# A change to a kernel

A Trainium2 kernel in raw Bass. Each change is traced through the code before it is run; then its result is given, and at the end why.

## The inputs

From the reference program:

~~~python
kernel_name = 'mk_hybrid_d1_jaxref_r4_432eb4'
~~~

The reference program's inputs, by name, type and shape:

~~~text
L0_attn_a_x: float32 [16, 512, 256]
L0_attn_a_ln1_w: float32 [256]
L0_attn_a_ln1_b: float32 [256]
L0_attn_a_ln2_w: float32 [256]
L0_attn_a_ln2_b: float32 [256]
L0_attn_a_time_decay: float32 [256]
L0_attn_a_time_first: float32 [256]
L0_attn_a_time_mix_k: float32 [1, 1, 256]
L0_attn_a_time_mix_v: float32 [1, 1, 256]
L0_attn_a_time_mix_r: float32 [1, 1, 256]
L0_attn_a_w_key: float32 [256, 256]
L0_attn_a_w_value: float32 [256, 256]
L0_attn_a_w_recept: float32 [256, 256]
L0_attn_a_w_output: float32 [256, 256]
L0_attn_a_f_time_mix_k: float32 [1, 1, 256]
L0_attn_a_f_time_mix_r: float32 [1, 1, 256]
L0_attn_a_f_w_key: float32 [256, 1024]
L0_attn_a_f_w_recept: float32 [256, 256]
L0_attn_a_f_w_value: float32 [1024, 256]
L0_attn_b_conv_w: float32 [256, 1, 4]
L0_attn_b_conv_b: float32 [256]
L0_attn_b_W_r: float32 [256, 256]
L0_attn_b_b_r: float32 [256]
L0_attn_b_W_i: float32 [256, 256]
L0_attn_b_b_i: float32 [256]
L0_attn_b_log_a: float32 [256]
L0_attn_b_W_out: float32 [256, 256]
L0_attn_b_gamma: float32 [256]
L0_ffn_scores: float32 [1024, 8]
L0_ffn_expert_weights: float32 [1024, 2]
L0_ffn_expert_indices: int32 [1024, 2]
L0_ffn_w1: float32 [8, 256, 1024]
L0_ffn_w2: float32 [8, 1024, 256]
L0_ffn_bias: float32 [256]
~~~

## The kernel

This version passes the check below. Parts that the changes do not touch are left out, as marked.

~~~python
import concourse.bass as bass
from concourse import mybir
from collections import namedtuple
from contextlib import ExitStack
F32 = mybir.dt.float32
F32R = mybir.dt.float32r
I32 = mybir.dt.int32
ALU = mybir.AluOpType
ACT = mybir.ActivationFunctionType
B, T, D = 16, 512, 256
P = 128
DC = D // P
TC = T // P
# ... lines 14 to 64 left out
RecBufs = namedtuple("RecBufs", "xc cv cv_parts rg ig aa om hs fo")
class Steps:
    def __init__(self, sem, names, runs, unit=1):
        self.sem, self.names, self.runs, self.unit = sem, names, runs, unit
    def count(self, run, name):
        return (run * len(self.names) + self.names.index(name) + 1) * self.unit
# ... lines 71 to 75 left out
    before = sum(n - n % NT <= m < n for m in MIXED)
    return PLAIN + before if n in MIXED else n % NT - before
def landed(n, part):
    return 16 * (n + 3 * sum(m < n for m in MIXED) + (2 * part if n in MIXED else 1))
def numbered(name, n):
    return [f"{name}{k}" for k in range(n)]
# ... lines 82 to 89 left out
def set_of(p):
    return int(p in SECOND_SET)
def hat_of(p):
    return 2 if p in HAT_IN_HIDDEN else int(p == HAT_IN_MIDDLE)
def hybrid_kernel(nc, x, vecs, bias_row, gamma_row, w_key, w_value, w_recept, w_output, f_w_key, f_w_recept,
                  f_w_value, w_r_t, w_i_t, w_out_t, expert_weights, expert_indices, w1, w2, out):
    ctx = ExitStack()
    with ctx:
# ... lines 98 to 101 left out
        def steps(name, names, runs):
            return Steps(sem(name), names, runs)
# ... lines 104 to 116 left out
        kw = [sb(f"kw_{part}", [P, 3, DC, D], F32R) for part in ("hi", "lo")]
        wo = sb("wo", [P, DC, D])
        fwk = [sb(f"fwk_{part}", [P, DC, FF], F32R) for part in ("hi", "lo")]
        fwr = sb("fwr", [P, DC, D])
        fwv = sb("fwv", [P, FC, D])
        gw = [sb(f"gw_{part}", [P, 2, DC, D], F32R) for part in ("hi", "lo")]
        gwo = sb("gwo", [P, DC, D])
# ... lines 124 to 173 left out
        rec_sets = [recurrence_set(space, cv_parts1), recurrence_set(timely, cv_parts2)]
# ... lines 175 to 200 left out
        def note(rows, n):
            note_at[0] += n
            return ew[0:rows, note_at[0] - n:note_at[0]]
# ... lines 204 to 214 left out
        psum = ctx.enter_context(nc.psum_tensor("psum", [P, 8, T], F32))
        bank_t = psum[:, 0:DC, :]
        rows_t = psum[:, 0:2, :].rearrange("p a (b n) -> p (a b) n", n=D)
# ... lines 218 to 241 left out
        ln1 = steps("ln1", numbered("st", TC) + numbered("ag", TC) + ["neg", "v0", "v1"], B)
        ln2 = steps("ln2", numbered("st", TC) + numbered("ag", TC) + ["neg", "v0"], B)
        ln3 = steps("ln3", numbered("st", TC) + numbered("ag", TC) + ["neg", "v0"], B)
        hat1 = steps("hat1", ["pow"] + numbered("h", TC) + ["keep"], B)
        hat2 = steps("hat2", ["pow"] + numbered("h", TC), B)
        hat3 = steps("hat3", ["pow"] + numbered("h", TC), B)
        tr_in = steps("tr_in", ["t"], B)
        tr_mid = steps("tr_mid", ["t"], B)
        tr_rec = steps("tr_rec", ["t"], B)
        ev1 = steps("ev1", numbered("e", DC), B)
        ev2 = steps("ev2", numbered("e", DC), B)
        ev3 = steps("ev3", numbered("x", DC) + numbered("c", DC), B)
        keep_y = steps("keep_y", numbered("y", TC), B)
        bias_spread = sem("bias_spread")
        plus_bias = landings("plus_bias", ["b"], B - NB)
        plus_z = landings("plus_z", ["z"], B)
        plus_bias2 = [landings(f"plus_bias2{n}", ["b"], (B - NB) // 2) for n in range(2)]
        mix1 = steps("mix1", ["d"] + numbered("k", DC) + numbered("v", DC) + numbered("r", DC), B)
        key_hi, value_hi, recept_hi = (steps(f"{name}_hi", ["hi"], B - 1) for name in ("key", "value", "recept"))
        key_lo, value_lo, recept_lo = (steps(f"{name}_lo", ["lo"], B - 1) for name in ("key", "value", "recept"))
        kvr = steps("kvr", numbered("k", DC) + numbered("v", DC) + numbered("r", DC), B)
        kvr_out = steps("kvr_out", numbered("k", DC) + numbered("v", DC) + numbered("r", DC), B)
        tops = steps("tops", ["i"] + numbered("m", DC), B)
        weight_now = steps("weight_now", numbered("q", DC), B)
        surplus = steps("surplus", numbered("d", DC), B)
        decays_in = steps("decays_in", ["below", "in"], B)
        ahead_made = sem("ahead_made")
        betas = steps("betas", numbered("b", DC), B)
        decayed = steps("decayed", ["dv"], B)
        weighted = steps("weighted", ["gv"], B)
        alphas = steps("alphas", numbered("a", DC), B)
        numerator = steps("numerator", ["num"], B)
        denominator = steps("denominator", ["den"], B)
        mixture = steps("mixture", ["gate", "out"], B)
        weight_made = steps("weight_made", ["g"], B)
        decays_out = steps("decays_out", ["dec"], B)
        inverse_made = steps("inverse_made", ["ln", "inv"], B)
        proj = steps("proj", ["o"], B)
        zsum = steps("zsum", ["z"], B)
        mix2 = steps("mix2", ["d"] + numbered("k", DC) + numbered("r", DC), B)
        mix2_hi = steps("mix2_hi", ["hi"], B)
        mix2_lo = steps("mix2_lo", ["lo"], B)
        fk = steps("fk", numbered("f", FC), B)
        relu = steps("relu", numbered("f", FC), B)
        sq = steps("sq", numbered("f", FC), B)
        fr = steps("fr", ["f"], B)
        fr_out = steps("fr_out", ["s"], B)
        fv = steps("fv", numbered("f", FC), B)
        comb = steps("comb", ["a", "g"], B)
        summed = landings("summed", ["x"], B - 1)
        summed_last = steps("summed_last", ["x"], 1)
        conv = steps("conv", [f"c{j}{c}" for j in (2, 1, 0) for c in range(DC)], B)
        conv_hi = steps("conv_hi", ["hi"], B)
        conv_lo = steps("conv_lo", ["lo"], B)
        gates = steps("gates", numbered("r", DC) + numbered("i", DC), B)
        gates_out = steps("gates_out", numbered("r", DC) + numbered("i", DC), B)
        decays_made = steps("decays_made", numbered("a", DC), B)
        root = steps("root", ["ln", "sc"], B)
        gin = steps("gin", ["in"], B)
        gin_b = steps("gin_b", ["b"], B)
        rec_na = steps("rec_na", ["na"], B - len(SQUARES))
# ... lines 303 to 309 stand in the diff
        res = landings("res", ["o"], B - 2)
        res_last = steps("res_last", ["o14", "o15"], 1)
        last_pow = steps("last_pow", ["ln", "p"], 1)
        route = steps("route", ["idx", "expert", "one", "rank", "n", "u", "p", "uf", "two", "left", "upto", "shift", "from", "at",
                                "ends", "moved", "row", "pos", "past", "past2", "second", "late", "tab", "slot"], 1)
        route_pe = steps("route_pe", ["spread", "counts", "ends", "slots", "experts"], 1)
        masks_made = sem("masks_made")
        idx_loaded = sem("idx_loaded")
        table_zeroed = sem("table_zeroed")
        table_written = sem("table_written")
        table_loaded = sem("table_loaded")
        lnf = steps("lnf", numbered("st", NCH) + numbered("ag", NCH) + ["neg", "v0"], 2)
        experts_rstd = sem("experts_rstd")
        experts_hat = steps("experts_hat", numbered("h", NCH), 2)
        xf_stored = sem("xf_stored")
        slot_loaded = [sem(f"slot_loaded{n}") for n in range(2)]
        gathered = [sem(f"gathered{n}") for n in range(2)]
        xs_t = sem("xs_t")
        xst_ready = sem("xst_ready")
        up = steps("up", ["a", "b"], 2 * NT)
        gelu = steps("gelu", ["a", "b"], 2 * NT)
        rows_up = steps("rows_up", ["a", "b"], len(MIXED))
        turned = steps("turned", ["a", "b"], len(MIXED))
        half_down = steps("half_down", ["h"], len(MIXED))
        tiles_done = sem("tiles_done")
        y_out = sem("y_out")
        y_stored = sem("y_stored")
        picks = [sem(f"picks{c}") for c in range(NCH)]
        biased = landings("biased", numbered("b", NB), 2)
        merged = steps("merged", [f"{n}{c}" for c in range(NCH) for n in ("p", "q")], 2)
        block = ctx.enter_context(nc.Block())
        def wide(ap, n):
            return ap[:].unsqueeze(1).to_broadcast([P, n, D])
        def col(name, c):
            return vec[:, COL[name] + c:COL[name] + c + 1]
        def rows_of(b):
            return xf[:, TC * b:TC * (b + 1), :] if b < NB else rows_ring[:, (b - NB) % NX]
        def load_turn(b):
            return max(b - 2, REC_TURN[ORDER.index(b - NX)] + 1 if NB + NX <= b < B else 0)
        def without_experts(p):
            return sum(b >= NB for b in ORDER[:p + 1]) - 1
        def await_bias2(eng, p):
            n = without_experts(p)
            if ORDER[p] >= NB:
                eng.wait_ge(plus_bias2[n % 2].sem, plus_bias2[n % 2].count(n // 2, "b"))
        def await_summed(eng, b):
            if b < B - 1:
                eng.wait_ge(summed.sem, summed.count(b, "x"))
            else:
                eng.wait_ge(summed_last.sem, summed_last.count(0, "x"))
        def await_apart(eng, semaphore, value):
            eng.wait_ge(semaphore, value)
            eng.sem_inc(passed, 1)
        @block.sync
        def _(sp):
# ... lines 365 to 381 left out
            for dst, src in ((wo, w_output), (fwr, f_w_recept), (fwv, f_w_value), (gwo, w_out_t)):
# ... lines 383 to 617 left out
        def _(pool):
# ... lines 619 to 740 left out
            def scaled_input(p):
                s = rec_sets[set_of(p)]
# ... lines 743 to 748 left out
            def residual(p):
# ... lines 750 to 752 left out
                pool.dma_start(rows_of(ORDER[p]).rearrange("p c d -> p (c d)"),
                               rec_sets[set_of(p)].fo.rearrange("p c d -> p (c d)"), accum_op=ALU.add).then_inc(res.sem, 16)
# ... lines 755 to 1033 left out
        def _(act):
# ... lines 1035 to 1103 left out
                act.wait_ge(fr.sem, fr.count(b, "f"))
                await_step(act, summed, b - 1, "x")
                nc.scalar.activation(sf[:].rearrange("p c d -> p (c d)"), bank_t.rearrange("p a t -> p (a t)"),
                                     ACT.Tanh, scale=0.5).then_inc(fr_out.sem, 1)
            def conv_in(p):
                s = rec_sets[set_of(p)]
                act.wait_ge(tr_rec.sem, tr_rec.count(p, "t"))
                await_step(act, gin, previous(p, set_of), "in")
                await_step(act, gates, previous(p, set_of), "i1")
                act.wait_ge(cols_made, 4 + set_of(p))
                for c in range(DC):
                    nc.scalar.activation(s.xc[:, c, 3:T + 3], bank_t[:, c, :], ACT.Copy).then_inc(ev3.sem, 1)
                for c in range(DC):
                    nc.scalar.activation(s.cv[:, c, :], bank_t[:, c, :], ACT.Identity, bias=col("conv_b", c),
                                         scale=col("conv3", c)).then_inc(ev3.sem, 1)
            def high_of_mix(b):
                await_step(act, fk, b - 1, f"f{FC - 1}")
                act.wait_ge(mix2.sem, mix2.count(b, "k1"))
                nc.scalar.activation(xfk[0][:], xfk_whole, ACT.Copy).then_inc(mix2_hi.sem, 1)
            def high_of_conv(p):
                s = rec_sets[set_of(p)]
                await_step(act, rec, previous(p, set_of), "h1")
                await_step(act, gin_b, previous(p, set_of), "b")
                act.wait_ge(conv.sem, conv.count(p, "c01"))
                nc.scalar.activation(s.cv_parts[0], s.cv[:], ACT.Copy).then_inc(conv_hi.sem, 1)
            def decay_gates_out(p):
                s = rec_sets[set_of(p)]
                await_step(act, res, previous(p, set_of), "o")
                for c in range(DC):
                    act.wait_ge(gates.sem, gates.count(p, f"r{c}"))
                    nc.scalar.activation(s.rg[:, c, :], ring[f"gr{c}"], ACT.Tanh, bias=half_b[:, c:c + 1], scale=0.5)\
                        .then_inc(gates_out.sem, 1)
            def input_gates_out(p):
                s = rec_sets[set_of(p)]
                for c in range(DC):
                    act.wait_ge(gates.sem, gates.count(p, f"i{c}"))
                    nc.scalar.activation(s.ig[:, c, :], ring[f"gi{c}"], ACT.Tanh, bias=half_b[:, DC + c:DC + c + 1],
                                         scale=0.5).then_inc(gates_out.sem, 1)
            def decays(p):
                if p == 0:
                    act.wait_ge(log_steps, LOG_STEPS)
                s = rec_sets[set_of(p)]
                act.wait_ge(gates.sem, gates.count(p, "i1"))
                for c in range(DC):
                    act.wait_ge(gates_out.sem, gates_out.count(p, f"r{c}"))
                    nc.scalar.activation(s.aa[:, c, :], s.rg[:, c, :], ACT.Exp, bias=log_a4[:, c:c + 1],
                                         scale=log_a4[:, c:c + 1]).then_inc(decays_made.sem, 1)
                if p in SQUARES:
                    for c in range(DC):
                        nc.scalar.activation(s.om[:, c, :], s.rg[:, c, :], ACT.Exp, bias=log_a8[:, c:c + 1],
                                             scale=log_a8[:, c:c + 1]).then_inc(squares.sem, 1)
            def root_of(p):
                s = rec_sets[set_of(p)]
                act.wait_ge(rec_om.sem, rec_om.count(p, "om"))
                nc.scalar.activation(s.om[:], s.om[:], ACT.Ln, scale=-0.25).then_inc(root.sem, 1)
# ... lines 1159 to 1167 stand in the diff
                        .then_inc(sumsq.sem, 1)
            def tile_columns(n):
                act.wait_ge(xs_t, n + 1)
                if n:
                    await_step(act, up, n - 1, "b")
                nc.scalar.activation(xst[:].rearrange("p a n -> p (a n)"), bank_e[:, 0:D], ACT.Copy).then_inc(xst_ready, 1)
            def rows_of_two(n, half_no):
                await_step(act, up, n, "ab"[half_no])
                nc.scalar.activation(hid_rows[half_no][:], bank_e, ACT.Copy).then_inc(rows_up.sem, 1)
            def gelu_of(n, half_no):
                if n == NT:
                    await_step(act, tr_rec, HAT_IN_HIDDEN[-1], "t")
                if n in MIXED:
                    await_step(act, turned, MIXED.index(n), "ab"[half_no])
                else:
                    await_step(act, up, n, "ab"[half_no])
                nc.scalar.activation(hidt[:, 4 * half_no:4 * half_no + 4, :].rearrange("p j n -> p (j n)"), bank_e,
                                     ACT.Gelu).then_inc(gelu.sem, 1)
            def rows_back(n):
                t = tile_of(n)
                act.wait_ge(tiles_done, n + 1)
                if n:
                    act.wait_ge(y_stored, 16 * n)
                nc.scalar.activation(ys[:], bank_e[:, 0:D], ACT.Copy).then_inc(y_out, 1)
                act.wait_ge(y_out, n + 1)
                act.dma_start(ys_rows[t * P:(t + 1) * P, :], ys[:]).then_inc(y_stored, 16)
            def turn_first():
                split_kvr_high()
                norm_in(0)
            def turn_0():
                keys_out(0)
                values_out(0)
                decay_exps(0)
                nc.scalar.preload_act_table_set(GELU_TANH)
                receptances_out(0)
                nc.scalar.preload_act_table_set(LOG_EXP)
                weight_exp(0)
                act.wait_ge(fk_loaded, 16)
                nc.scalar.activation(fwk[0][:], fwk_whole, ACT.Copy).then_inc(split_his, 1)
                inverse(0)
                act.wait_ge(gates_loaded, 32)
                nc.scalar.activation(gw[0][:], gw_whole, ACT.Copy).then_inc(split_his, 1)
                act.wait_ge(weights_loaded, 96)
                nc.scalar.mul(wo[:], wo[:], 0.5).then_inc(split_his, 1)
                norm_in(1)
                high_of_value(1)
                high_of_key(1)
                nc.scalar.mul(fwv[:], fwv[:], 0.5).then_inc(split_his, 1)
                high_of_receptance(1)
                norm_mid(0)
                keys_out(1)
                values_out(1)
            def turn_1():
                nc.scalar.preload_act_table_set(GELU_TANH)
                receptances_out(1)
# ... lines 1223 to 2065 left out
        def _(pe):
# ... lines 2067 to 2082 left out
            def rows(dst, src, w, chunks, st, tokens=range(TC)):
                for k in tokens:
                    for c in range(chunks):
                        last = nc.tensor.matmul(dst[:, k, :], src[:, c, k * P:(k + 1) * P], w[:, c, :],
                                                start=c == 0, stop=c == chunks - 1)
                last.then_inc(st.sem, 1)
# ... lines 2089 to 2123 left out
                await_step(pe, relu, b - 2, "f7")
                for c in range(DC):
                    if c:
                        pe.wait_ge(kvr_out.sem, kvr_out.count(b, "k0"))
                    columns_of(ring[f"v{c}"], b, 1, c, xv, value_parts)
            def recept_columns(b):
                if b:
                    pe.wait_ge(recept_lo.sem, recept_lo.count(b - 1, "lo"))
                else:
                    pe.wait_ge(mix1.sem, mix1.count(b, "r1"))
                for c in range(DC):
                    await_step(pe, kvr_out, b, ("k1", "v0")[c])
                    columns_of(ring[f"r{c}"], b, 2, c, xr, recept_parts)
            def outputs(b):
                if b == 0:
                    pe.wait_ge(split_his, 3)
                    pe.wait_ge(weights_loaded, 6 * 16)
                pe.wait_ge(mixture.sem, mixture.count(b, "out"))
                rows(rows_t, mixed, wo, DC, proj)
            def channel_key(b, j, gates_between=-1):
                if j == 0:
                    if b == 0:
                        pe.wait_ge(split_los, 1)
                    pe.wait_ge(mix2_lo.sem, mix2_lo.count(b, "lo"))
                if j < 3:
                    await_step(pe, kvr_out, b + 1, ("v1", "r0", "r1")[j])
                    await_step(pe, relu, b - 1, ("f5", "f6", "f7")[j])
                elif j < 5:
                    pe.wait_ge(relu.sem, relu.count(b, f"f{j - 3}"))
                else:
                    await_step(pe, gates_out, gates_between, ("r1", "i0", "i1")[j - 5])
                    await_step(pe, relu, b, ("f3", "f4", "f2")[j - 5])
                columns_split(ring[f"f{j}"], fwk, j, xfk, fk)
            def channel_value(b, j):
                pe.wait_ge(sq.sem, sq.count(b, f"f{j}"))
                if b == 0:
                    pe.wait_ge(split_his, 4)
                if j == 0:
                    await_step(pe, comb, b - 1, "g")
                for k in range(TC):
                    last = nc.tensor.matmul(rows4[:, k, :], hid[:, j % NHID, k * P:(k + 1) * P], fwv[:, j, :],
                                            start=j == 0 and k % 2 == 0, stop=j == FC - 1, skip_group_check=True)
                last.then_inc(fv.sem, 1)
            def receptances(b):
                pe.wait_ge(mix2.sem, mix2.count(b, "r1"))
                rows(rows_t, xfr, fwr, DC, fr)
            def gate_products(p, first_freed):
                if p == 0:
                    pe.wait_ge(split_los, 2)
                pe.wait_ge(conv_lo.sem, conv_lo.count(p, "lo"))
                for n, name in enumerate("ri"):
                    for c in range(DC):
                        if (n, c) != (1, 1):
                            await_step(pe, *first_freed[2 * n + c])
                        else:
                            pe.wait_ge(gates_out.sem, gates_out.count(p, "r0"))
# ... lines 2180 to 2186 stand in the diff
                    pe.wait_ge(y_out, n)
                for c in range(DC):
                    last = nc.tensor.transpose(bank_e[:, c * P:(c + 1) * P], xs[n % 2][:, c * P:(c + 1) * P], ident[:])
                last.then_inc(xs_t, 1)
            def tile_up(n, half_no):
                if half_no == 0:
                    pe.wait_ge(xst_ready, n + 1)
                    pe.wait_ge(slot_loaded[0], landed(n, 1))
                else:
                    await_step(pe, gelu, n, "a")
                for j in range(4):
                    for c in range(DC):
                        at = (4 * half_no + j) * P
                        last = nc.tensor.matmul(bank_e[:, j * P:(j + 1) * P], ew1[:, c, at:at + P], xst[:, c, :],
                                                start=c == 0, stop=c == DC - 1)
                last.then_inc(up.sem, 1)
            def tile_down(n):
                await_step(pe, gelu, n, "b")
                pe.wait_ge(slot_loaded[1], landed(n, 1))
                for j in range(FC):
                    last = nc.tensor.matmul(bank_e[:, 0:D], hidt[:, j, :], ew2[:, j, :], start=j == 0, stop=j == FC - 1)
                last.then_inc(tiles_done, 1)
            def unit_rows(x):
                return slice(x * UNIT, (x + 1) * UNIT)
            def two_up(n, half_no):
                if half_no == 0:
                    pe.wait_ge(xst_ready, n + 1)
                else:
                    await_step(pe, rows_up, MIXED.index(n), "a")
                pe.wait_ge(slot_loaded[half_no], landed(n, 1))
                for c in range(DC):
                    for x in range(2):
                        last = nc.tensor.matmul(bank_e[unit_rows(x), :], xst[:, c, unit_rows(x)], two_w1[half_no][:, x, c, :],
                                                start=c == 0, stop=c == DC - 1)
                last.then_inc(up.sem, 1)
            def two_turn(n, half_no):
                await_step(pe, rows_up, MIXED.index(n), "b")
                if half_no:
                    await_step(pe, gelu, n, "a")
                for j in range(4):
                    last = nc.tensor.transpose(bank_e[:, j * P:(j + 1) * P], hid_rows[half_no][:, j * P:(j + 1) * P], ident[:])
                last.then_inc(turned.sem, 1)
            def two_down(n):
                await_step(pe, gelu, n, "b")
                for half_no in range(2):
                    pe.wait_ge(slot_loaded[half_no], landed(n, 2))
                    for j in range(4 * half_no, 4 * half_no + 4):
                        for x in range(2):
                            last = nc.tensor.matmul(bank_e[unit_rows(x), 0:D], hidt[:, j, unit_rows(x)],
                                                    two_w2[half_no][:, x, j % 4, :], start=j == 0, stop=j == FC - 1)
                    if half_no == 0:
                        last.then_inc(half_down.sem, 1)
                last.then_inc(tiles_done, 1)
            def routing_spread():
                pe.wait_ge(masks_made, 18)
# ... lines 2242 to 3009 left out
        def _(dve):
# ... lines 3011 to 3181 left out
            def residual_mid(b):
                dve.wait_ge(proj.sem, proj.count(b, "o"))
                dve.wait_ge(keep_y.sem, keep_y.count(b, f"y{TC - 1}"))
                nc.vector.tensor_tensor(z[:], rows_t, y[:], ALU.add).then_inc(zsum.sem, 1)
# ... lines 3186 to 3189 left out
            def gated_values(b):
                dve.wait_ge(fr_out.sem, fr_out.count(b, "s"))
                dve.wait_ge(fv.sem, fv.count(b, f"f{FC - 1}"))
                for part in (slice(0, TC // 2), slice(TC // 2, TC)):
                    nc.vector.scalar_tensor_tensor(sf[:, part, :], sf[:, part, :], 1.0, rows4[:, part, :],
# ... lines 3195 to 3204 left out
                                            rstd[n][:, col0 + c:col0 + c + 1], ALU.add, ALU.mult).then_inc(st.sem, 1)
            def rows_in():
                rows_scaled(xhat[0], rows_of(0), 0, TC, hat1, 0)
            def rows_mid(b):
                await_step(dve, tr_mid, b - 1, "t")
                await_step(dve, fr, b - 1, "f")
                rows_scaled(xhat[1], z, 1, 0, hat2, b)
            def third_stats(p):
                b = ORDER[p]
                if b < NB:
                    dve.wait_ge(merged.sem, merged.count(0, f"q{TC * (b + 1) - 1}"))
                else:
                    await_summed(dve, b)
                await_step(dve, hat3, p - 1, f"h{TC - 1}")
                norm_stats(rows_of(b), 2, ln3, p, TC)
            def taps(p):
                s = rec_sets[set_of(p)]
                dve.wait_ge(ev3.sem, ev3.count(p, "c1"))
                for j in (2, 1, 0):
                    for c in range(DC):
                        if j < 2:
                            dve.wait_ge(conv.sem, conv.count(p, f"c{j + 1}{c}"))
                        nc.vector.scalar_tensor_tensor(s.cv[:, c, :], s.xc[:, c, j:j + T], col(f"conv{j}", c), s.cv[:, c, :],
                                                       ALU.mult, ALU.add).then_inc(conv.sem, 1)
            def split_taps(p):
                s = rec_sets[set_of(p)]
                await_step(dve, rec, previous(p, set_of), "h1")
                await_step(dve, gin_b, previous(p, set_of), "b")
                if p not in HI_OF_RECS:
                    dve.wait_ge(conv.sem, conv.count(p, "c01"))
                    high_part(s.cv, s.cv_parts, conv_hi)
                low_part(s.cv, s.cv_parts, p, conv_hi, conv_lo)
            def scales(p):
                s = rec_sets[set_of(p)]
                if p in SQUARES:
                    dve.wait_ge(squares.sem, squares.count(SQUARES.index(p), "q1"))
                else:
                    run = len([q for q in range(p) if q not in SQUARES])
                    dve.wait_ge(decays_made.sem, decays_made.count(p, "a1"))
                    nc.vector.tensor_tensor(s.om[:], s.aa[:], s.aa[:], ALU.mult).then_inc(rec_na.sem, 1)
                    dve.wait_ge(rec_na.sem, rec_na.count(run, "na"))
                nc.vector.tensor_scalar(s.om[:], s.om[:], -1.0, -TINY, ALU.add, ALU.min).then_inc(rec_om.sem, 1)
            def recur(p):
                s = rec_sets[set_of(p)]
                dve.wait_ge(decays_made.sem, decays_made.count(p, "a1"))
                dve.wait_ge(gin_b.sem, gin_b.count(p, "b"))
                for c in range(DC):
                    nc.vector.tensor_tensor_scan(s.hs[:, c, :], s.aa[:, c, :], s.ig[:, c, :], 0.0, ALU.mult, ALU.add)\
                        .then_inc(rec.sem, 1)
            def mean_square(p):
                dve.wait_ge(sumsq.sem, sumsq.count(p, f"s{TC - 1}"))
                nc.vector.tensor_scalar(msq[:], ssq[:], 1.0 / D, EPS_RMS, ALU.mult, ALU.add).then_inc(fin.sem, 1)
            def finish(p):
                s = rec_sets[set_of(p)]
                if p < B - 1:
# ... lines 3260 to 3266 stand in the diff
            def route_first():
                dve.wait_ge(idx_loaded, 16)
                nc.vector.tensor_copy(choice_f, choice_i.rearrange("c (p k) -> c k p", k=TOPK)).then_inc(route.sem, 1)
            def route_ranks():
                dve.wait_ge(route_pe.sem, route_pe.count(0, "spread"))
                nc.vector.tensor_copy(expert_at, bank_e[:, P:P + 1]).then_inc(route.sem, 1)
                dve.wait_ge(route.sem, route.count(0, "expert"))
                nc.vector.tensor_scalar(onehot, bank_e[:, 0:P], expert_at, None, ALU.is_equal).then_inc(route.sem, 1)
                dve.wait_ge(route.sem, route.count(0, "one"))
                nc.vector.tensor_tensor_scan(rank, ones.to_broadcast([P, P]), onehot, 0.0, ALU.mult, ALU.add)\
                    .then_inc(route.sem, 1)
            def route_counts():
                dve.wait_ge(route_pe.sem, route_pe.count(0, "counts"))
                nc.vector.tensor_scalar(nunits_i[:, 0:1], bank_e[:, P + 1:P + 2], float(UNIT - 1), None, ALU.add)\
                    .then_inc(route.sem, 1)
                dve.wait_ge(route.sem, route.count(0, "n"))
                for n, size in enumerate((UNIT, P)):
                    nc.vector.tensor_scalar(nunits_i[:, n + 1:n + 2], nunits_i[:, 0:1], size.bit_length() - 1, None,
                                            ALU.logical_shift_right).then_inc(route.sem, 1)
                dve.wait_ge(route.sem, route.count(0, "p"))
                nc.vector.tensor_copy(nunits, nunits_i[:, 1:3]).then_inc(route.sem, 1)
                dve.wait_ge(route.sem, route.count(0, "uf"))
                units, pairs = nunits[:, 0:1], nunits[:, 1:2]
                nc.vector.tensor_scalar(of_pairs[:, 0:1], pairs, 2.0, None, ALU.mult).then_inc(route.sem, 1)
                nc.vector.scalar_tensor_tensor(of_pairs[:, 1:2], pairs, -2.0, units, ALU.mult, ALU.add).then_inc(route.sem, 1)
                nc.vector.tensor_scalar(singles_shift, pairs, -2.0 * UNIT, float(UNIT * (UNITS - 1)), ALU.mult, ALU.add)\
                    .then_inc(route.sem, 1)
            def route_second():
                dve.wait_ge(route_pe.sem, route_pe.count(0, "ends"))
                nc.vector.tensor_scalar(shift, bank_e[:, P + 2:P + 3], -1.0, None, ALU.add).then_inc(route.sem, 1)
                nc.vector.scalar_tensor_tensor(single_from, nunits[:, 1:2], 2.0 * UNIT, bank_e[:, P + 3:P + 4],
                                               ALU.mult, ALU.subtract).then_inc(route.sem, 1)
                dve.wait_ge(route.sem, route.count(0, "upto"))
                nc.vector.tensor_tensor(single_at, singles_shift, bank_e[:, P + 4:P + 5], ALU.subtract).then_inc(route.sem, 1)
                nc.vector.tensor_copy(ends, bank_e[:, P + 5:P + 7]).then_inc(route.sem, 1)
                dve.wait_ge(route.sem, route.count(0, "at"))
                nc.vector.tensor_scalar(moved, rank, single_from, single_at, ALU.is_gt, ALU.mult).then_inc(route.sem, 1)
                dve.wait_ge(route.sem, route.count(0, "moved"))
                nc.vector.scalar_tensor_tensor(rank, rank, shift, moved, ALU.add, ALU.add).then_inc(route.sem, 1)
                dve.wait_ge(route.sem, route.count(0, "row"))
                nc.vector.tensor_tensor(rank, rank, onehot, ALU.mult).then_inc(route.sem, 1)
                nc.vector.tensor_scalar(past[:, 0:NUSE], unit_no, ends[:, 0:1], None, ALU.is_ge).then_inc(route.sem, 1)
                nc.vector.tensor_scalar(past[:, NUSE:2 * NUSE], unit_no, ends[:, 1:2], float(UNITS - 1), ALU.add, ALU.is_le)\
                    .then_inc(route.sem, 1)
            def route_third():
                dve.wait_ge(route_pe.sem, route_pe.count(0, "experts"))
                paired, single = bank_e[0:1, 40:40 + NUSE], bank_e[0:1, 40 + NUSE:40 + 2 * NUSE]
                nc.vector.tensor_scalar(of_second, single, float(E - 1), float(-E), ALU.min, ALU.add).then_inc(route.sem, 1)
                dve.wait_ge(route.sem, route.count(0, "second"))
                nc.vector.scalar_tensor_tensor(of_second, paired, E - 0.5, of_second, ALU.is_ge, ALU.mult).then_inc(route.sem, 1)
                dve.wait_ge(route.sem, route.count(0, "late"))
                nc.vector.tensor_tensor(table[0:1, 0:NUSE], paired, of_second, ALU.add).then_inc(route.sem, 1)
                nc.vector.tensor_copy(slot_i[:], bank_e[:, 16:16 + NCH * TOPK]).then_inc(route.sem, 1)
            def experts_norm_first(f):
                if f:
                    await_step(dve, res, ORDER.index(0), "o")
                else:
                    await_summed(dve, 0)
                for c in range(TC):
                    nc.vector.bn_stats(stats[3][:, c, :], xf[:, c, :]).then_inc(lnf.sem, 1)
            def experts_norm(f):
                if f:
                    await_step(dve, res, ORDER.index(NB - 1), "o")
                else:
                    await_summed(dve, NB - 1)
                norm_stats(xf, 3, lnf, f, NCH, TC)
            def experts_rows(f):
                dve.wait_ge(experts_rstd, f + 1)
# ... lines 3335 to 3342 stand in the diff
                        if k:
                            await_step(dve, merged, f, f"p{c}")
                        nc.vector.scalar_tensor_tensor(xf[:, c, :], picked[:, c, k, :], choice_w[:, c, k:k + 1], xf[:, c, :],
                                                       ALU.mult, ALU.add).then_inc(merged.sem, 1)
            def split_weights(n, lo, whole, hi):
                dve.wait_ge(split_his, n)
                nc.vector.tensor_tensor(lo[:], whole, hi[:].bitcast(F32), ALU.subtract).then_inc(split_los, 1)
            def gated_input(p):
                s = rec_sets[set_of(p)]
                dve.wait_ge(gates_out.sem, gates_out.count(p, "i1"))
                dve.wait_ge(conv.sem, conv.count(p, "c01"))
                nc.vector.scalar_tensor_tensor(s.ig[:], s.ig[:], 1.0, s.cv[:], ALU.add, ALU.mult).then_inc(gin.sem, 1)
            def scaled_input(p):
                s = rec_sets[set_of(p)]
                dve.wait_ge(root.sem, root.count(p, "sc"))
                dve.wait_ge(gin.sem, gin.count(p, "in"))
                nc.vector.tensor_tensor(s.ig[:], s.ig[:], s.om[:], ALU.mult).then_inc(gin_b.sem, 1)
            def residual(p):
                dve.wait_ge(fin.sem, fin.count(p, f"f{TC - 1}"))
                await_bias2(dve, p)
                nc.vector.tensor_tensor(rows_of(ORDER[p]), rows_of(ORDER[p]), rec_sets[set_of(p)].fo, ALU.add)\
                    .then_inc(res_last.sem, 1)
            def turn_first():
                stats_in(0)
                dve.wait_ge(vec_made, 3)
                exponent()
                rows_in()
                log_of_sigmoid()
                first_differences(0)
                mixed_key(0)
                mixed_value(0)
                mixed_receptance(0)
                stats_in(1)
                weights_ahead(0)
                surpluses(0)
            def turn_0():
                route_first()
                weights_decayed(0)
                split_kvr_low()
                weights_now(0)
                beta_sums(0)
                decayed_values(0)
                denominators(0)
                weighted_values(0)
                alpha_sums(0)
                numerators(0)
                gated(0)
                first_differences(1)
                mixed_key(1)
                mixed_value(1)
                residual_mid(0)
                mixed_receptance(1)
                second_stats(0)
                split_weights(1, fwk[1], fwk_whole, fwk[0])
                rows_mid(0)
# ... lines 3398 to 3493 left out
            def turn_4():
# ... lines 3495 to 3498 left out
                nc.vector.memset(rec_sets[0].xc[:, :, 0:3], 0.0).then_inc(cols_made, 1)
# ... lines 3500 to 3670 left out
            def turn_9():
# ... lines 3672 to 3690 left out
                merge(0, 0)
# ... lines 3692 to 3705 left out
                merge(0, 1)
# ... lines 3707 to 3907 left out
                channel_mix_high(14)
                gated_values(13)
                low_of_value(15)
                low_of_receptance(15)
                weights_ahead(15)
                third_stats(13)
                channel_mix_low(14)
                channel_mix_receptance(14)
                surpluses(15)
                weights_decayed(15)
                mean_square(12)
                weights_now(15)
                finish(12)
                taps(13)
                split_taps(13)
                beta_sums(15)
                decayed_values(15)
                denominators(15)
                gated_input(13)
                alpha_sums(15)
                weighted_values(15)
                numerators(15)
                gated(15)
                scales(13)
                residual_mid(15)
                second_stats(15)
            def turn_16():
                recur(13)
                second_differences(15)
                channel_mix_key(15)
                channel_mix_high(15)
                channel_mix_low(15)
                channel_mix_receptance(15)
                gated_values(14)
                third_stats(14)
                mean_square(13)
                dve.wait_ge(mixture.sem, mixture.count(B - 1, 'out'))
                nc.vector.memset(rec_sets[1].xc[:, :, 0:3], 0.0).then_inc(cols_made, 1)
                finish(13)
                taps(14)
                split_taps(14)
                scales(14)
                gated_input(14)
                scaled_input(14)
                recur(14)
                gated_values(15)
                combine_last()
                third_stats(15)
                mean_square(14)
                finish(14)
                residual(14)
                taps(15)
                split_taps(15)
                scales(15)
                gated_input(15)
# ... lines 3963 to 3972 stand in the diff
            turn_2()
            turn_3()
            turn_4()
            turn_5()
            turn_6()
            turn_7()
            turn_8()
            turn_9()
            turn_10()
            turn_11()
            turn_12()
            turn_13()
            turn_14()
            turn_15()
            turn_16()
def kernel(**inputs):
    import numpy as np
    import concourse.bacc as bacc
    from concourse.bass_utils import run_bass_kernel_spmd
    def given(name):
        return np.asarray(inputs[name])
    a, b = "L0_attn_a_", "L0_attn_b_"
    conv_w = given(b + "conv_w")
    vectors = [given(a + "ln1_w"), given(a + "ln1_b"), given(a + "ln2_w"), given(a + "ln2_b"),
               given(a + "time_decay"), given(a + "time_first"), given(a + "time_mix_k").reshape(-1),
               given(a + "time_mix_v").reshape(-1), given(a + "time_mix_r").reshape(-1),
               given(a + "f_time_mix_k").reshape(-1), given(a + "f_time_mix_r").reshape(-1),
               given(b + "conv_b"), given(b + "b_r"), given(b + "b_i"), given(b + "log_a")]
    vectors += [conv_w[:, 0, j] for j in range(4)]
    packed = np.concatenate([v.reshape(2, 128).T for v in vectors], axis=1)
    arrays = {
        "x": given(a + "x"), "vecs": packed, "bias": given("L0_ffn_bias"), "gamma": given(b + "gamma"),
        "w_key": given(a + "w_key"), "w_value": given(a + "w_value"), "w_recept": given(a + "w_recept"),
        "w_output": given(a + "w_output"), "f_w_key": given(a + "f_w_key"), "f_w_recept": given(a + "f_w_recept"),
        "f_w_value": given(a + "f_w_value"), "w_r_t": given(b + "W_r").T, "w_i_t": given(b + "W_i").T,
        "w_out_t": given(b + "W_out").T, "expert_weights": given("L0_ffn_expert_weights"),
        "expert_indices": given("L0_ffn_expert_indices"), "w1": given("L0_ffn_w1"), "w2": given("L0_ffn_w2"),
    }
    arrays = {name: np.ascontiguousarray(v) for name, v in arrays.items()}
    nc = bacc.Bacc("TRN2", target_bir_lowering=False, num_devices=1)
    args = [nc.dram_tensor("in_" + name, v.shape, mybir.dt.from_np(v.dtype), kind="ExternalInput").ap()
            for name, v in arrays.items()]
    out = nc.dram_tensor("out", (B, T, D), F32, kind="ExternalOutput").ap()
    hybrid_kernel(nc, *args, out)
    r = run_bass_kernel_spmd(nc, [{"in_" + name: v for name, v in arrays.items()}], core_ids=[0])
    return r.results[0]["out"]
~~~

## The check

Each version is built for the chip and then run in the instruction-level simulator with its race detector on. The run must end, and the outputs must be finite and agree with the reference within bounds. A version can fail by a data race, a semaphore race, a deadlock, NaN or inf, wrong values, a read of memory that it has not written, or a refusal by the build. The simulator fills memory that was never written with NaN and refuses most reads of bytes that still belong to an earlier tile.

## Change 1, to the kernel above

~~~diff
--- before.py
+++ after.py
@@ -303,7 +303,8 @@
         squares = steps("squares", numbered("q", DC), len(SQUARES))
         rec_om = steps("rec_om", ["om"], B)
         rec = steps("rec", ["h0", "h1"], B)
-        rproj = steps("rproj", ["o"], B)
+        rproj = steps("rproj", ["o"], B - 1)
+        rproj_last = steps("rproj_last", numbered("o", TC // 2), 1)
         sumsq = steps("sumsq", numbered("s", TC), B)
         fin = steps("fin", ["ms"] + numbered("f", TC), B)
         fin_pow = steps("fin_pow", ["p"], B - 1)
@@ -1159,9 +1160,12 @@
                 act.wait_ge(root.sem, root.count(p, "ln"))
                 nc.scalar.activation(s.om[:], s.om[:], ACT.Exp, scale=0.5).then_inc(root.sem, 1)
             def sums_of_squares(p):
-                act.wait_ge(rproj.sem, rproj.count(p, "o"))
+                if p < B - 1:
+                    act.wait_ge(rproj.sem, rproj.count(p, "o"))
                 await_step(act, fin, p - 1, "ms")
                 for c in range(TC):
+                    if p == B - 1:
+                        act.wait_ge(rproj_last.sem, rproj_last.count(0, f"o{c // 2}"))
                     if c:
                         act.wait_ge(sumsq.sem, sumsq.count(p, f"s{c - 1}"))
                     nc.scalar.activation(square[:], rows_t[:, c, :], ACT.Square, accum_out=ssq[:, c:c + 1])\
@@ -2180,7 +2184,11 @@
                         columns_split(ring[f"g{name}{c}"], [w[:, n] for w in gw], c, rec_sets[set_of(p)].cv_parts, gates)
             def rec_products(p):
                 pe.wait_ge(rec.sem, rec.count(p, "h1"))
-                rows(rows_t, rec_sets[set_of(p)].hs, gwo, DC, rproj)
+                if p < B - 1:
+                    rows(rows_t, rec_sets[set_of(p)].hs, gwo, DC, rproj)
+                else:
+                    for k in range(0, TC, 2):
+                        rows(rows_t, rec_sets[set_of(p)].hs, gwo, DC, rproj_last, (k, k + 1))
             def tile_in(n):
                 pe.wait_ge(gathered[n % 2], 16 * (n // 2 + 1))
                 if n:
@@ -3260,7 +3268,10 @@
                     dve.wait_ge(fin_pow.sem, fin_pow.count(p, "p"))
                 else:
                     dve.wait_ge(last_pow.sem, last_pow.count(0, "p"))
-                dve.wait_ge(rproj.sem, rproj.count(p, "o"))
+                if p < B - 1:
+                    dve.wait_ge(rproj.sem, rproj.count(p, "o"))
+                else:
+                    dve.wait_ge(rproj_last.sem, rproj_last.count(0, f"o{TC // 2 - 1}"))
                 for c in range(TC):
                     nc.vector.scalar_tensor_tensor(s.fo[:, c, :], rows_t[:, c, :], rms[:, c:c + 1], gamma[:],
                                                    ALU.mult, ALU.mult).then_inc(fin.sem, 1)
@@ -3335,8 +3346,8 @@
                 for c in range(NCH):
                     nc.vector.tensor_scalar(xfn[:, c, :], xf[:, c, :], negmean[3][:, c:c + 1], rstd[3][:, c:c + 1],
                                             ALU.add, ALU.mult).then_inc(experts_hat.sem, 1)
-            def merge(f, b):
-                for c in range(TC * b, TC * (b + 1)):
+            def merge(f, b, part=range(TC)):
+                for c in (TC * b + k for k in part):
                     dve.wait_ge(picks[c], 16 * TOPK * (f + 1))
                     await_step(dve, biased, f, f"b{b}")
                     for k in range(TOPK):
@@ -3963,10 +3974,11 @@
                 scaled_input(15)
                 recur(15)
                 merge(1, 0)
+                merge(1, 1, range(2))
                 mean_square(15)
                 finish(15)
                 residual(15)
-                merge(1, 1)
+                merge(1, 1, range(2, TC))
             turn_first()
             turn_0()
             turn_1()
~~~

### Trace

1. The hunks in order.
 - Semaphores: `rproj` drops to `B - 1` runs, and a new `rproj_last` has names o0, o1 and one run.
 - ACT `sums_of_squares`: for p = 15 the single wait becomes a wait inside the loop over c.
 - PE `rec_products`: for p = 15 two calls of `rows` into `rows_t` (PSUM banks 0 and 1), each with its own increment.
 - DVE `finish`: for p = 15 it waits on `rproj_last` o1.
 - DVE `merge` takes a `part` of chunks.
 - DVE last turn: `merge(1, 1)` is cut in two, chunks 4, 5 before `mean_square(15)` and 6, 7 after `residual(15)`. It touches `xf`, `picked`, `choice_w`, `merged`, `picks`, `biased`.

2. Counts of the new semaphore. `count(run, name)` is `(run * len(names) + index + 1) * unit`. TC = 512 // 128 = 4, so the names are o0 and o1, worth 1 and 2. PE runs `for k in range(0, TC, 2)`: k = 0 with tokens (0, 1), then k = 2 with tokens (2, 3). In `rows`, `last.then_inc(st.sem, 1)` stands after both loops, so each call increments once, on its final matmul. The semaphore reaches 1, then 2. ACT waits at c = 0, 1, 2, 3 for `o{c // 2}`: 1, 1, 2, 2. DVE waits for `o{TC // 2 - 1}` = o1 = 2. All values are reached, by a single incrementing engine.

3. Does 1 really mean that rows 0 and 1 are complete? The Trainium skill's TensorE page says that matmuls start and complete in program order, and its PSUM page that an increment attached to the matmul fires on its completion. The increment is on token 1, c = 1, the last of four matmuls for tokens 0 and 1. Both rows are then written.

4. Bank conflict: ACT can read row 0 while PE still writes rows 2 and 3. `rows_t` is `psum[:, 0:2, :].rearrange("p a (b n) -> p (a b) n", n=D)`. A bank is T = 512 fp32 = 2 KiB, and n = 256, so rows 0, 1 lie in bank 0 and rows 2, 3 in bank 1. During c = 0, 1 ACT reads bank 0 and PE writes only bank 1. At c = 2 ACT waits for 2, after which PE has no more writes of this product. The split falls exactly on the bank boundary, so the PSUM page's collision rule is kept.

5. Accumulation bits. Each token starts with `start=c == 0` and stops at c = 1 before the next token begins. Token 1's start clears the bits of bank 0 after token 0 is finished, and token 3's does so in bank 1 after token 2; data are left alone. The sequence of matmuls is identical to the old one for tokens 0..3.

6. ACT's other hazards. `await_step(act, fin, p - 1, "ms")` still precedes the loop, so `ssq` from p = 14 has been consumed. `square[:]` is rewritten only after `sumsq` s{c-1}. The wait on `rproj_last` is merely earlier in the iteration. For p = 0..14 the path is as before, with `rproj` values 1..15, and 15 runs produce 15 increments.

7. Is a wait for the sixteenth `rproj` value left anywhere? Printed uses are `sums_of_squares`, `rec_products` and `finish`; all three branch on `p < B - 1`. Unprinted lines could hold another use; they do not decide anything here.

8. DVE `finish(15)` reads `rows_t` in both banks. It waits for value 2, so both products are complete. `mean_square(15)` before it waited for `sumsq` s3, so ACT has finished reading the banks as well: no ACT-DVE overlap on either bank.

9. `merge` by hand. With the default, part = 0..3 gives c = TC*b .. TC*b+3, as before, for `merge(0, 0)`, `merge(0, 1)` and `merge(1, 0)`. The generator's k is local to the generator, so the inner `for k in range(TOPK)` does not disturb it. The new calls give c = 4, 5, then c = 6, 7. `merged` names run p0, q0, ..., p7, q7; f = 1 adds 16. DVE increments remain in that order: p4, q4, p5, q5, later p6, q6, p7, q7. The internal wait `p{c}` for the second pick is kept in each, so the read-modify-write of `xf[:, c, :]` stays ordered. A consumer waiting for q7 still needs the second call.

10. Could the earlier `merge(1, 1, range(2))` block DVE for ever? It waits for `picks[4]`, `picks[5]` and `biased` b1 of f = 1. The already preceding `merge(1, 0)` waits for `picks[0..3]` of f = 1, whose rows are gathered from expert results spread over tiles. The question is whether anything behind chunk 4's picks needs `mean_square(15)`, `finish(15)` or `residual(15)`. The experts' second pass takes its rows from `res` at `ORDER.index(0)` and `ORDER.index(NB - 1)`; `res` has `B - 2` runs, so both turns are below 14. PE's tile functions wait on expert semaphores, and `rows_back` on `tiles_done` and `y_stored`. None of those printed waits names `fin` of p = 15 or `res_last`. Issue order of the gathers and of the `biased` transfers on Pool is left out; what is printed gives no cycle.

11. Conversely, does the work of p = 15 on other engines depend on the second half? ACT's `sums_of_squares(15)` needs `rproj_last` and `fin` ms of p = 14, and neither waits for this merge. PE's product needs `rec` h1 of p = 15, issued by `recur(15)` ahead of the merges. So `mean_square(15)` can always proceed once chunks 4, 5 are merged.

12. Memory of the moved merges. `residual(15)` touches `rows_of(ORDER[15])` and `fo`. Batches 0 and 1 sit at turns below 14, so ORDER[15] is at least NB and its rows are in `rows_ring`, not `xf`. Moving chunks 4, 5 ahead of it meets no shared bytes. One extra semaphore beside roughly 110 printed names is small, though the full total cannot be formed.

13. Weighing: no printed line gives a race, an unreachable count or a cycle. The riskiest new access is ACT's read of rows 0, 1 while PE fills rows 2, 3; the `rearrange` that puts the pairs in separate banks, with the `o{c // 2}` wait, closes it. The residual doubt is an unprinted Pool order or `rproj` use. The forecast is a pass.

Verdict before the run: it passes the check (chance of passing: 88 in 100).

### Result

The version passed the check.

## Why change 1 passed

A near version failed with a data race:

~~~text
PsumBankConflict: PSUM bank conflict (core 0): Activation READ(psum) and the earlier PE WRITE(psum) both use PSUM bank 0, partitions 0-31, and nothing orders them: the earlier instruction is PE instruction #4102 and engine Activation is only synchronized with PE instructions through #4100.
Prior Instruction I-11155 :  PE Matmult out=[dt.float32@psum_set+256:[[4096, 128], [1, 256]]] in=[dt.float32@gwo_set+256:[[512, 128], [1, 256]], dt.float32@space_set+2694:[[7174, 128], [1, 128]]] start_tensor_calc=False stop_tensor_calc=True tile_size=(128, 128) tile_position=(0, 0)  update:S[rproj_last]++1
[cut]
~~~

From that version to this one:

~~~diff
--- before.py
+++ after.py
@@ -305,5 +305,5 @@
         rec = steps("rec", ["h0", "h1"], B)
         rproj = steps("rproj", ["o"], B - 1)
-        rproj_last = steps("rproj_last", numbered("o", TC), 1)
+        rproj_last = steps("rproj_last", numbered("o", TC // 2), 1)
         sumsq = steps("sumsq", numbered("s", TC), B)
         fin = steps("fin", ["ms"] + numbered("f", TC), B)
@@ -1166,5 +1166,5 @@
                 for c in range(TC):
                     if p == B - 1:
-                        act.wait_ge(rproj_last.sem, rproj_last.count(0, f"o{c}"))
+                        act.wait_ge(rproj_last.sem, rproj_last.count(0, f"o{c // 2}"))
                     if c:
                         act.wait_ge(sumsq.sem, sumsq.count(p, f"s{c - 1}"))
@@ -2188,6 +2188,6 @@
                     rows(rows_t, rec_sets[set_of(p)].hs, gwo, DC, rproj)
                 else:
-                    for k in range(TC):
-                        rows(rows_t, rec_sets[set_of(p)].hs, gwo, DC, rproj_last, [k])
+                    for k in range(0, TC, 2):
+                        rows(rows_t, rec_sets[set_of(p)].hs, gwo, DC, rproj_last, (k, k + 1))
             def tile_in(n):
                 pe.wait_ge(gathered[n % 2], 16 * (n // 2 + 1))
@@ -3272,5 +3272,5 @@
                     dve.wait_ge(rproj.sem, rproj.count(p, "o"))
                 else:
-                    dve.wait_ge(rproj_last.sem, rproj_last.count(0, f"o{TC - 1}"))
+                    dve.wait_ge(rproj_last.sem, rproj_last.count(0, f"o{TC // 2 - 1}"))
                 for c in range(TC):
                     nc.vector.scalar_tensor_tensor(s.fo[:, c, :], rows_t[:, c, :], rms[:, c:c + 1], gamma[:],
~~~

The change lets `sums_of_squares(15)` read `rows_t` on ACT before PE has finished the whole product. The danger is a shared PSUM bank, not shared bytes.

`rows_t` views banks 0 and 1 as four rows of 256 columns, so rows 0, 1 fill bank 0 and rows 2, 3 fill bank 1. PE increments `rproj_last` after each pair, `for k in range(0, TC, 2)`, and ACT waits for `f"o{c // 2}"`. The wanted values are 1, 1, 2, 2. When ACT reads row 0, PE has only bank 1 left to write; when it reads row 2, PE is done.

The near version signalled every row, with `range(TC)`, `[k]` and `f"o{c}"`. Its message names an unordered ACT read and PE write in bank 0. The PE write #4102 goes to `psum_set+256`, row 1, and carries `rproj_last` ++. ACT was synchronized only through #4100, likely the end of row 0, so the read is likely that of c = 0, though the message does not print it.

The deciding rule comes from the message, which treats a read and a write of one bank and quadrant by two engines, with nothing to order them, as a conflict. The Trainium skill's PSUM page states the same, disjoint columns included.

The trace in hindsight. The forecast was right. Step 4 decided it: the pairs of rows coincide with the banks, and the near version's failure confirms that this split is what matters. Step 3 supports it with the matmul completion order. 

Steps 7, 10 and 12 leaned on left-out lines: other uses of `rproj`, the Pool order, and the values of `ORDER` and `NB`. The pass settles for the checker that the earlier `merge(1, 1, range(2))` neither hangs nor races, and that the extra semaphore fits. Behaviour on the chip is not run.

To carry over. When a PSUM result is handed over in parts so that another engine starts early, work out which bank and quadrant each part occupies and check that the signal comes only after the producer's last write there that does not itself wait for the reader, not merely after its write to the row being read.
